# Language-biased top-2 LoRA mixture into a low-rank FFN, residual added

A Trainium2 kernel in raw Bass, and a series of changes to it. Each change is traced through the code, then its result is given.

The kernel first splits each fp32 operand into a high and a low F32R part and multiplies with three products per pair; PE accumulates the product of `W` and `V` over 16 chunks in the four `fin` banks, and ACT and DVE split it into `proj_hi` and `proj_lo`. It then walks 16 token tiles in 8 pairs: `project` writes gate logits, expert rows and part of the latent into `pj`, DVE forms the top-2 gates, and `half_t`, `transpose_gh` and `mix` build the transposed latent in `zt`. The first and last pairs are expanded plainly by `expand`, and the six between use seven block products on sums prepared in `zs` and `tsum`. SP loads and stores, Pool writes the low part of `xt`, builds `tsum` and adds some results, ACT writes high parts and exponentials, and DVE writes low parts, gates and residual sums. Every cross-engine order, and many a same-engine one, rests on counting semaphores, and several buffers (`zh`, `y`, `tsum`, `th`) reuse the memory of finished ones.

## The inputs

The reference program's inputs, by name, type and shape:

~~~text
x: float32 [32, 64, 1024]
itok_B_0_7: int32 [32]
L0_cond_W: float32 [1024, 1024]
L0_cond_Wr: float32 [8, 1024]
L0_cond_A: float32 [8, 16, 1024]
L0_cond_B: float32 [8, 1024, 16]
L0_ffn_U: float32 [1024, 256]
L0_ffn_S: float32 [256]
L0_ffn_V: float32 [1024, 256]
~~~

## The kernel

This version passes the check below.

~~~python
from contextlib import ExitStack
import concourse.bass as bass
from concourse import mybir
F32 = mybir.dt.float32
F32R = mybir.dt.float32r
I32 = mybir.dt.int32
U32 = mybir.dt.uint32
ALU = mybir.AluOpType
ACT = mybir.ActivationFunctionType
LANG_BIAS = 5.0
SCALING = 32.0 / 16.0
def adaln_ffn(nc, xt, x, ids, VW, W, AW, B, U, S, out):
    P = 128
    TILES, _, DC, _ = xt.shape
    D = DC * P
    E = 8
    ER = AW.shape[2] - E
    R = ER // E
    OC, _, HQ = W.shape
    O = OC * P
    RANK = U.shape[1] * P
    MC = RANK // P
    BANK = 512
    HALF = D // BANK
    CPB = BANK // P
    LOG = ER
    Z0 = ER + E
    COLS = ER + E + RANK
    TCOLS = ER + E + P
    MH = HQ // P
    WRING = 4
    XTR = 4
    XR = 6
    GATE_STEPS = 7
    FINS = 4
    assert ER == P and O == D and DC == 2 * MH and RANK * 2 == BANK and COLS <= BANK
    x_v = x.rearrange("(g p) d -> g p d", p=P)
    out_v = out.rearrange("b t d -> (b t) d").rearrange("(g p) d -> g p d", p=P)
    with ExitStack() as ctx:
        def sb(name, shape, dt):
            return ctx.enter_context(nc.sbuf_tensor(name, shape, dt))
        def bank(name):
            return ctx.enter_context(nc.psum_tensor(name, [P, BANK], F32))
        def sem(name):
            return ctx.enter_context(nc.semaphore(name))
        x_all = sb("x_all", [P, XR, D], F32)
        xt_raw = sb("xt_raw", [P, XTR, DC, P], F32)
        xT_hi = sb("xT_hi", [P, XTR, DC, P], F32R)
        xT_lo = sb("xT_lo", [P, XTR, DC, P], F32R)
        vw_raw = sb("vw_raw", [P, OC, RANK + HQ], F32)
        w_raw = sb("w_raw", [P, OC, HQ], F32)
        w_hi = sb("w_hi", [P, WRING, HQ], F32R)
        w_lo = sb("w_lo", [P, WRING, HQ], F32R)
        v_hi = sb("v_hi", [P, OC, RANK], F32R)
        v_lo = sb("v_lo", [P, OC, RANK], F32R)
        aw_raw = sb("aw_raw", [P, DC, ER + E], F32)
        b_hi = sb("b_hi", [P, OC, ER], F32R)
        b_lo = sb("b_lo", [P, OC, ER], F32R)
        proj_hi = sb("proj_hi", [P, DC, COLS], F32R)
        proj_lo = sb("proj_lo", [P, DC, COLS], F32R)
        us_hi = sb("us_hi", [P, MC, O], F32R)
        us_lo = sb("us_lo", [P, MC, O], F32R)
        s_col = sb("s_col", [P, MC], F32)
        bv_hi = sb("bv_hi", [P, RANK], F32R)
        bv_lo = sb("bv_lo", [P, RANK], F32R)
        ident = sb("ident", [P, P], F32)
        zeros = sb("zeros", [P, P], F32R)
        ids_i = sb("ids_i", [P, TILES], I32)
        ids_f = sb("ids_f", [P, TILES], F32)
        iota_e = sb("iota_e", [P, E], F32)
        target = sb("target", [P, TILES, E], F32)
        logit = sb("logit", [P, E], F32)
        top = sb("top", [P, 8], F32)
        top_i = sb("top_i", [P, 8], U32)
        dtop = sb("dtop", [P, 2], F32)
        etop = sb("etop", [P, 2], F32)
        esum = sb("esum", [P, 1], F32)
        rsum = sb("rsum", [P, 1], F32)
        chosen = sb("chosen", [P, 2, E], F32)
        pick = sb("pick", [P, 2, E], F32)
        gate = sb("gate", [P, E], F32)
        gh = sb("gh", [P, 2, ER], F32)
        ghT_hi = sb("ghT_hi", [P, 2 * P], F32R)
        ghT_lo = sb("ghT_lo", [P, 2 * P], F32R)
        z_sb = sb("z_sb", [P, 2, P], F32)
        zs = sb("zs", [P, 5, P], F32)
        zh = w_hi[:, :, :].rearrange("p c n -> p (c n)")[:, 0:2 * 7 * P].rearrange("p (q j n) -> p q j n", q=2, j=7)
        zl = w_lo[:, :, :].rearrange("p c n -> p (c n)")[:, 0:2 * 7 * P].rearrange("p (q j n) -> p q j n", q=2, j=7)
        w_flat = w_raw[:, :, :].rearrange("p c n -> p (c n)")
        b_raw = w_flat[:, 0:OC * ER].rearrange("p (c n) -> p c n", c=OC)
        u_raw = w_flat[:, OC * ER:OC * ER + MC * O].rearrange("p (m o) -> p m o", m=MC)
        y = vw_raw[:, :, :].rearrange("p c n -> p (c n)")[:, 0:MC * O].rearrange("p (m o) -> p m o", m=MC)
        tsum = vw_raw[:, :, :].rearrange("p c n -> p (c n)")[:, MC * O:2 * MC * O].rearrange("p (j n) -> p j n", n=BANK)
        ups = vw_raw[:, :, :].rearrange("p c n -> p (c n)")[:, 2 * MC * O:2 * MC * O + 3 * BANK].rearrange(
            "p (j n) -> p j n", n=BANK)
        th = v_hi[:, :, :].rearrange("p c n -> p (c n)").rearrange("p (j n) -> p j n", n=BANK)
        tl = v_lo[:, :, :].rearrange("p c n -> p (c n)").rearrange("p (j n) -> p j n", n=BANK)
        pj = [bank("pj0"), bank("pj1")]
        fin = [bank(f"fin{n}") for n in range(FINS)]
        gt = bank("gt")
        zt = bank("zt")
        gt_both = gt[:, 0:2 * P]
        bv_ps = gt[:, RANK:2 * RANK]
        zt_v = zt[:, :].rearrange("p (m t n) -> p m t n", m=MC, t=2)
        vw_load = [sem(f"vw_load{k}") for k in range(OC)]
        vw_rest_load = sem("vw_rest_load")
        w_load = [sem(f"w_load{k}") for k in range(OC)]
        aw_load = sem("aw_load")
        b_load = sem("b_load")
        u_load = sem("u_load")
        s_load = sem("s_load")
        ids_load = sem("ids_load")
        xt_load = [sem(f"xt_load{j}") for j in range(XTR)]
        x_load = [sem(f"x_load{j}") for j in range(XR)]
        stored = [sem(f"stored{j}") for j in range(XR)]
        act_warm = sem("act_warm")
        const = sem("const")
        setup = sem("setup")
        w_hi_done = sem("w_hi_done")
        w_first_hi = sem("w_first_hi")
        w_lo_done = sem("w_lo_done")
        v_hi_done = sem("v_hi_done")
        v_lo_done = sem("v_lo_done")
        w_used = sem("w_used")
        aw_hi = sem("aw_hi")
        aw_lo = sem("aw_lo")
        b_hi_done = sem("b_hi_done")
        b_lo_done = sem("b_lo_done")
        p_ready = sem("p_ready")
        p_hi = sem("p_hi")
        p_lo = sem("p_lo")
        us_hi_done = sem("us_hi_done")
        us_lo_done = sem("us_lo_done")
        bv_done = sem("bv_done")
        bv_hi_done = sem("bv_hi_done")
        bv_lo_done = sem("bv_lo_done")
        xt_hi = sem("xt_hi")
        xt_lo = sem("xt_lo")
        pj_done = sem("pj_done")
        xt_used = sem("xt_used")
        gate_step = sem("gate_step")
        dtop_ready = sem("dtop_ready")
        exp_done = sem("exp_done")
        gh_done = sem("gh_done")
        gt_done = sem("gt_done")
        gt_hi = sem("gt_hi")
        gt_lo = sem("gt_lo")
        z_copied = sem("z_copied")
        zt_done = sem("zt_done")
        x22_copied = sem("x22_copied")
        sums_done = sem("sums_done")
        za_hi = sem("za_hi")
        za_lo = sem("za_lo")
        zb_hi = sem("zb_hi")
        zb_lo = sem("zb_lo")
        y_done = sem("y_done")
        tsum_done = sem("tsum_done")
        th_done = sem("th_done")
        tl_done = sem("tl_done")
        prod = sem("prod")
        u_copied = sem("u_copied")
        fin_read = sem("fin_read")
        side_add = sem("side_add")
        end_prod = sem("end_prod")
        end_read = sem("end_read")
        LAST = TILES - 1
        PAIRS = TILES // 2
        FAST = PAIRS - 2
        HEAD_PRODS = 2 * HALF
        PRODS = 7
        READS = 6
        ADDS = 3
        bank_a, bank_b, bank_c, bank_d = fin
        def w_chunk(i):
            return vw_raw[:, i // 2, RANK:RANK + HQ] if i % 2 == 0 else w_raw[:, i // 2, :]
        block = ctx.enter_context(nc.Block())
        @block.sync
        def _(sp):
            def load_w(k):
                sp.dma_start(w_raw[:, k, :], W[k, :, :]).then_inc(w_load[k], 16)
            def load_xt(t):
                if t >= XTR:
                    sp.wait_ge(xt_lo, t - XTR + 1)
                sp.dma_start(xt_raw[:, t % XTR, :, :], xt[t, :, :, :]).then_inc(xt_load[t % XTR], 16)
            def load_x(t):
                if t >= XR:
                    sp.wait_ge(stored[t % XR], 16 * (t // XR))
                sp.dma_start(x_all[:, t % XR, :], x_v[t, :, :]).then_inc(x_load[t % XR], 16)
            def store_head(t):
                sp.wait_ge(end_read, HALF * t + HALF)
                sp.dma_start(out_v[t, :, :], x_all[:, t % XR, :]).then_inc(stored[t % XR], 16)
            def store_pair(p):
                sp.wait_ge(fin_read, READS * (p - 1) + 6)
                sp.dma_start(out_v[2 * p, :, :], x_all[:, (2 * p) % XR, :]).then_inc(stored[(2 * p) % XR], 16)
                sp.wait_ge(side_add, ADDS * (p - 1) + 3)
                sp.dma_start(out_v[2 * p + 1, :, :], x_all[:, (2 * p + 1) % XR, :]).then_inc(stored[(2 * p + 1) % XR], 16)
            first = RANK + P
            sp.dma_start(vw_raw[:, 0, 0:first], VW[0, :, 0:first]).then_inc(vw_load[0], 16)
            load_w(0)
            load_w(1)
            for k in range(2, OC):
                sp.dma_start(vw_raw[:, k, :], VW[k, :, :]).then_inc(vw_load[k], 16)
                load_w(k)
                if k == 2:
                    sp.dma_start(ids_i[:, :], ids).then_inc(ids_load, 16)
                if k == 4:
                    sp.dma_start(aw_raw[:, :, :], AW).then_inc(aw_load, 16)
                if k == 5:
                    load_xt(0)
                if k == 6:
                    sp.wait_ge(w_lo_done, 4)
                    sp.dma_start(b_raw, B).then_inc(b_load, 16)
            for t in range(1, XTR):
                load_xt(t)
            sp.dma_start(s_col[:, :], S).then_inc(s_load, 16)
            sp.wait_ge(w_lo_done, 12)
            sp.dma_start(u_raw, U).then_inc(u_load, 16)
            for t in range(XR):
                load_x(t)
            for p in range(PAIRS):
                if 2 * p >= XR:
                    load_x(2 * p)
                    load_x(2 * p + 1)
                if 2 * p + XTR < TILES:
                    load_xt(2 * p + XTR)
                    load_xt(2 * p + 1 + XTR)
                if p == 2:
                    store_head(0)
                    store_head(1)
                if p >= 3:
                    store_pair(p - 2)
            p = PAIRS - 2
            sp.wait_ge(fin_read, READS * (p - 1) + 4)
            sp.dma_start(out_v[2 * p, :, 0:BANK], x_all[:, (2 * p) % XR, 0:BANK]).then_inc(stored[(2 * p) % XR], 16)
            sp.wait_ge(fin_read, READS * (p - 1) + 5)
            sp.wait_ge(side_add, ADDS * (p - 1) + 3)
            sp.dma_start(out_v[2 * p + 1, :, :], x_all[:, (2 * p + 1) % XR, :]).then_inc(stored[(2 * p + 1) % XR], 16)
            sp.wait_ge(fin_read, READS * (p - 1) + 6)
            sp.dma_start(out_v[2 * p, :, BANK:D], x_all[:, (2 * p) % XR, BANK:D]).then_inc(stored[(2 * p) % XR], 16)
            for n in range(5):
                t, lo, hi = ((LAST - 1, 0, BANK), (LAST - 1, BANK, D), (LAST, 0, BANK),
                             (LAST, BANK, BANK + BANK // 2), (LAST, BANK + BANK // 2, D))[n]
                sp.wait_ge(end_read, HEAD_PRODS + n + 1)
                sp.dma_start(out_v[t, :, lo:hi], x_all[:, t % XR, lo:hi]).then_inc(stored[t % XR], 16)
            for j in range(XR):
                n = len(range(j, TILES, XR)) + (2 if j == LAST % XR else 1 if j in ((LAST - 1) % XR, (LAST - 3) % XR) else 0)
                sp.wait_ge(stored[j], 16 * n)
        @block.gpsimd
        def _(pool):
            nc.gpsimd.memset(zeros[:, :].bitcast(F32), 0.0).then_inc(const, 1)
            nc.gpsimd.memset(ident[:, :], 0.0).then_inc(const, 1)
            pool.wait_ge(const, 2)
            nc.gpsimd.affine_select(out=ident[:, :], in_=ident[:, :], compare_op=ALU.not_equal, fill=1.0,
                                    base=0, pattern=[[-1, P]], channel_multiplier=1).then_inc(const, 1)
            for e in range(E):
                nc.gpsimd.memset(iota_e[:, e:e + 1], float(e)).then_inc(const, 1)
            def split_x(t):
                pool.wait_ge(xt_hi, t + 1)
                nc.gpsimd.tensor_sub(xT_lo[:, t % XTR, :, :], xt_raw[:, t % XTR, :, :],
                                     xT_hi[:, t % XTR, :, :].bitcast(F32)).then_inc(xt_lo, 1)
            def make_tsum(j):
                if j == 1:
                    pool.wait_ge(tsum_done, 1)
                if j == 3:
                    pool.wait_ge(tsum_done, 2)
                a, b = ((y[:, 0, BANK:], y[:, 0, 0:BANK]), (y[:, 1, BANK:], tsum[:, 0, :]),
                        (y[:, 1, BANK:], y[:, 0, BANK:]), (y[:, 1, 0:BANK], tsum[:, 1, :]))[j]
                nc.gpsimd.tensor_sub(tsum[:, j, :], a, b).then_inc(tsum_done, 1)
            def side(t, n, j):
                cols = slice(n * BANK, (n + 1) * BANK)
                pool.wait_ge(x_load[t % XR], 16 * (t // XR + 1))
                nc.gpsimd.tensor_add(x_all[:, t % XR, cols], x_all[:, t % XR, cols], ups[:, j, :]).then_inc(side_add, 1)
            split_x(0)
            split_x(1)
            split_x(2)
            pool.wait_ge(gh_done, 2)
            split_x(3)
            pool.wait_ge(y_done, 2)
            for j in range(4):
                make_tsum(j)
            for p in range(1, PAIRS):
                if p < PAIRS - 1:
                    pool.wait_ge(gh_done, 2 * p + 2)
                    split_x(2 * p + 2)
                    split_x(2 * p + 3)
                if p >= 2:
                    pool.wait_ge(fin_read, READS * (p - 2) + 1)
                    side(2 * p - 1, 0, 1)
                    side(2 * p - 2, 1, 1)
                    pool.wait_ge(fin_read, READS * (p - 2) + 3)
                    side(2 * p - 1, 1, 2)
        @block.tensor
        def _(pe):
            def triple(dst, l_hi, l_lo, r_hi, r_lo, first, last, shared=False):
                nc.tensor.matmul(dst, l_hi, r_hi, start=first, stop=False, skip_group_check=shared)
                nc.tensor.matmul(dst, l_hi, r_lo, start=False, stop=False, skip_group_check=shared)
                return nc.tensor.matmul(dst, l_lo, r_hi, start=False, stop=last, skip_group_check=shared)
            def p_dst(h, m):
                j = MH * h + m
                return fin[j // 2][:, RANK * (j % 2):RANK * (j % 2 + 1)]
            def p_first():
                last = None
                pe.wait_ge(v_hi_done, 1)
                for m in range(MH):
                    if m == 0:
                        pe.wait_ge(w_first_hi, 1)
                    if m == 1:
                        pe.wait_ge(w_hi_done, 1)
                    cols = slice(m * P, (m + 1) * P)
                    nc.tensor.matmul(p_dst(0, m), w_hi[:, 0, cols], v_hi[:, 0, :], start=False, stop=False,
                                     skip_group_check=True)
                pe.wait_ge(v_lo_done, 1)
                for m in range(MH):
                    cols = slice(m * P, (m + 1) * P)
                    nc.tensor.matmul(p_dst(0, m), w_hi[:, 0, cols], v_lo[:, 0, :], start=False, stop=False,
                                     skip_group_check=True)
                pe.wait_ge(w_lo_done, 1)
                for m in range(MH):
                    cols = slice(m * P, (m + 1) * P)
                    last = nc.tensor.matmul(p_dst(0, m), w_lo[:, 0, cols], v_hi[:, 0, :], start=False, stop=True,
                                            skip_group_check=True)
                last.then_inc(w_used, 1)
            def p_chunk(i):
                k, h = divmod(i, 2)
                pe.wait_ge(w_lo_done, i + 1)
                if h == 0:
                    pe.wait_ge(v_lo_done, k + 1)
                for m in range(MH):
                    cols = slice(m * P, (m + 1) * P)
                    last = triple(p_dst(h, m), w_hi[:, i % WRING, cols], w_lo[:, i % WRING, cols],
                                  v_hi[:, k, :], v_lo[:, k, :], False, True, shared=True)
                    if k == OC - 1 and m % 2 == 1:
                        last.then_inc(p_ready, 1)
                if k < OC - 1:
                    last.then_inc(w_used, 1)
            def project(t):
                q, r = t % 2, t % XTR
                pe.wait_ge(xt_lo, t + 1)
                if t >= 2:
                    pe.wait_ge(gh_done, t - 1)
                    pe.wait_ge(z_copied, t - 1)
                for k in range(DC):
                    if t == 0 and k == 0:
                        pe.wait_ge(aw_lo, 1)
                    if t == 0 and k % 2 == 0:
                        pe.wait_ge(p_lo, k // 2 + 1)
                    last = triple(pj[q][:, 0:TCOLS], xT_hi[:, r, k, :], xT_lo[:, r, k, :],
                                  proj_hi[:, k, 0:TCOLS], proj_lo[:, k, 0:TCOLS], k == 0, k == DC - 1)
                    if t == 2 and k == MH:
                        mix(0)
                last.then_inc(pj_done, 1)
            def half_t(p):
                r = (2 * p) % XTR
                dst = zt_v[:, 1, :, :]
                for k in range(DC):
                    last = triple(dst, proj_hi[:, k, TCOLS:COLS], proj_lo[:, k, TCOLS:COLS],
                                  xT_hi[:, r:r + 2, k, :], xT_lo[:, r:r + 2, k, :], k == 0, False, shared=True)
                    if k == 2:
                        pe.wait_ge(z_copied, 2 * p + 2)
                        for t in range(2):
                            nc.tensor.matmul(zt_v[:, 0, t, :], z_sb[:, t, :], ident[:, :], start=False, stop=False,
                                             is_transpose=True, skip_group_check=True)
                last.then_inc(xt_used, 1)
            def zt_free(p):
                if p >= 1:
                    pe.wait_ge(za_lo, p)
                if p == 1:
                    pe.wait_ge(zb_lo, 1)
                if p >= 2:
                    pe.wait_ge(sums_done, 4 * (p - 1))
            def transpose_gh(p):
                pe.wait_ge(gh_done, 2 * p + 2)
                if p >= 1:
                    pe.wait_ge(gt_lo, p)
                for t in range(2):
                    last = nc.tensor.transpose(gt[:, t * P:(t + 1) * P], gh[:, t, :], ident[:, :])
                last.then_inc(gt_done, 1)
            def mix(p):
                if p == 0:
                    pe.wait_ge(bv_lo_done, 1)
                pe.wait_ge(gt_lo, p + 1)
                for m in range(MC):
                    cols = slice(m * P, (m + 1) * P)
                    last = triple(zt[:, 2 * m * P:2 * (m + 1) * P], bv_hi[:, cols], bv_lo[:, cols],
                                  ghT_hi[:, :], ghT_lo[:, :], False, True, shared=True)
                last.then_inc(zt_done, 1)
            def product(p, dst, x, y_hi, y_lo, first, last):
                q = p % 2
                triple(dst[:, :], zh[:, q, x, :], zl[:, q, x, :], y_hi, y_lo, first, last, shared=True).then_inc(prod, 1)
            def us(m, n):
                cols = slice(n * BANK, (n + 1) * BANK)
                return us_hi[:, m, cols], us_lo[:, m, cols]
            def t_of(j):
                return th[:, j, :], tl[:, j, :]
            def free_bank(p, end_count, read_count):
                if p == 1:
                    pe.wait_ge(end_read, end_count)
                else:
                    pe.wait_ge(fin_read, READS * (p - 2) + read_count)
            def p1(p):
                pe.wait_ge(za_lo, p + 1)
                free_bank(p, 1, 4)
                product(p, bank_a, 0, *us(0, 0), True, False)
            def p6(p):
                pe.wait_ge(zb_lo, p + 1)
                free_bank(p, 2, 1)
                product(p, bank_b, 4, *t_of(1), True, True)
            def p7(p):
                free_bank(p, 3, 5)
                product(p, bank_c, 5, *t_of(2), True, False)
            def p5(p):
                free_bank(p, 4, 6)
                product(p, bank_d, 3, *t_of(0), True, False)
            def p2(p):
                pe.wait_ge(u_copied, p)
                product(p, bank_a, 1, *us(1, 0), False, True)
            def p4(p):
                pe.wait_ge(fin_read, READS * (p - 1) + 2)
                product(p, bank_c, 2, *t_of(3), False, True)
            def p3(p):
                pe.wait_ge(fin_read, READS * (p - 1) + 3)
                product(p, bank_d, 6, *us(1, 1), False, True)
            def first_part(p):
                if p == 1:
                    pe.wait_ge(tl_done, 2)
                p1(p)
                p6(p)
                p7(p)
                p5(p)
                p2(p)
            def second_part(p):
                p4(p)
                p3(p)
            def expand(q, dst, x, lo, hi):
                for m in range(MC):
                    last = triple(dst[:, 0:hi - lo], zh[:, q, x + m, :], zl[:, q, x + m, :],
                                  us_hi[:, m, lo:hi], us_lo[:, m, lo:hi], m == 0, m == MC - 1)
                last.then_inc(end_prod, 1)
            def make_bv():
                pe.wait_ge(b_lo_done, 1)
                for c in range(OC):
                    last = triple(bv_ps, b_hi[:, c, :], b_lo[:, c, :], v_hi[:, c, :], v_lo[:, c, :],
                                  c == 0, c == OC - 1)
                last.then_inc(bv_done, 1)
            pe.wait_ge(const, 1)
            zero_row = zeros[:, :].rearrange("p (o n) -> p o n", o=1).to_broadcast([P, CPB, P])
            for n in range(7):
                nc.tensor.matmul(fin[n % FINS][:, :].rearrange("p (c n) -> p c n", c=CPB), zeros[:, :],
                                 zero_row, start=True, stop=True)
            p_first()
            for i in range(1, 2 * OC):
                p_chunk(i)
            pe.wait_ge(const, 3)
            project(0)
            make_bv()
            project(1)
            half_t(0)
            transpose_gh(0)
            for p in range(1, PAIRS):
                project(2 * p)
                if p >= 3:
                    second_part(p - 2)
                project(2 * p + 1)
                if p == 1:
                    pe.wait_ge(us_lo_done, MC)
                    pe.wait_ge(za_lo, 1)
                    expand(0, bank_a, 0, 0, BANK)
                    expand(0, bank_b, 0, BANK, D)
                    pe.wait_ge(zb_lo, 1)
                    expand(0, bank_c, MC, 0, BANK)
                    expand(0, bank_d, MC, BANK, D)
                else:
                    first_part(p - 1)
                transpose_gh(p)
                zt_free(p)
                half_t(p)
                mix(p)
            p = PAIRS - 2
            q = (PAIRS - 1) % 2
            second_part(p)
            pe.wait_ge(za_lo, PAIRS)
            pe.wait_ge(fin_read, READS * (p - 1) + 1)
            expand(q, bank_b, 0, 0, BANK)
            pe.wait_ge(fin_read, READS * (p - 1) + 4)
            expand(q, bank_a, 0, BANK, D)
            pe.wait_ge(zb_lo, PAIRS)
            pe.wait_ge(fin_read, READS * (p - 1) + 5)
            expand(q, bank_c, MC, 0, BANK)
            pe.wait_ge(fin_read, READS * (p - 1) + 6)
            expand(q, bank_d, MC, BANK, BANK + BANK // 2)
            pe.wait_ge(end_read, HEAD_PRODS + 1)
            expand(q, bank_b, MC, BANK + BANK // 2, D)
        @block.scalar
        def _(act):
            def split_w(i):
                k, h = divmod(i, 2)
                if i == 0:
                    act.wait_ge(vw_rest_load, 16)
                    nc.scalar.copy(w_hi[:, 0, P:HQ], w_chunk(0)[:, P:HQ]).then_inc(w_hi_done, 1)
                    return
                if h == 1:
                    act.wait_ge(w_load[k], 16)
                if i >= WRING:
                    act.wait_ge(w_used, i - WRING + 1)
                nc.scalar.copy(w_hi[:, i % WRING, :], w_chunk(i)).then_inc(w_hi_done, 1)
            def split_v(k):
                act.wait_ge(vw_load[k], 16)
                nc.scalar.copy(v_hi[:, k, :], vw_raw[:, k, 0:RANK]).then_inc(v_hi_done, 1)
            def split_p(b):
                act.wait_ge(p_ready, b + 1)
                nc.scalar.copy(proj_hi[:, 2 * b:2 * b + 2, Z0:COLS],
                               fin[b][:, :].rearrange("p (c n) -> p c n", c=2)).then_inc(p_hi, 1)
            def split_x(t):
                act.wait_ge(xt_load[t % XTR], 16 * (t // XTR + 1))
                if t >= XTR:
                    act.wait_ge(xt_used, (t - XTR) // 2 + 1)
                nc.scalar.copy(xT_hi[:, t % XTR, :, :], xt_raw[:, t % XTR, :, :]).then_inc(xt_hi, 1)
            def split_us(m):
                nc.scalar.copy(us_hi[:, m, :], y[:, m, :]).then_inc(us_hi_done, 1)
            def make_y(m):
                nc.scalar.activation(y[:, m, :], u_raw[:, m, :], ACT.Copy, scale=s_col[:, m:m + 1]).then_inc(y_done, 1)
            def split_t(b):
                act.wait_ge(tsum_done, 2 * b + 2)
                nc.scalar.copy(th[:, 2 * b:2 * b + 2, :], tsum[:, 2 * b:2 * b + 2, :]).then_inc(th_done, 1)
            def zh_free(p):
                if p == 2:
                    act.wait_ge(end_prod, HEAD_PRODS)
                if p >= 3:
                    act.wait_ge(prod, PRODS * (p - 2))
            def split_za(p):
                act.wait_ge(zt_done, p + 1)
                zh_free(p)
                nc.scalar.copy(zh[:, p % 2, 0:MC, :], zt_v[:, :, 0, :]).then_inc(za_hi, 1)
            def split_zb_plain(p):
                act.wait_ge(za_lo, p + 1)
                nc.scalar.copy(zh[:, p % 2, MC:2 * MC, :], zt_v[:, :, 1, :]).then_inc(zb_hi, 1)
            def copy_x22(p):
                if p >= 2:
                    act.wait_ge(zb_lo, p)
                nc.scalar.copy(zs[:, 0, :], zt_v[:, 1, 1, :]).then_inc(x22_copied, 1)
            def split_zb(p):
                act.wait_ge(sums_done, 4 * (p - 1) + 4)
                nc.scalar.copy(zh[:, p % 2, 2:7, :], zs[:, :, :]).then_inc(zb_hi, 1)
            def copy_u(p):
                act.wait_ge(prod, PRODS * (p - 1) + 1)
                if p >= 2:
                    act.wait_ge(fin_read, READS * (p - 2) + 1)
                nc.scalar.copy(ups[:, 0, :], bank_a[:, :]).then_inc(u_copied, 1)
            def split_gh(p):
                act.wait_ge(gt_done, p + 1)
                nc.scalar.copy(ghT_hi[:, :], gt_both).then_inc(gt_hi, 1)
            def copy_z(t):
                act.wait_ge(gate_step, GATE_STEPS * t + 1)
                nc.scalar.copy(z_sb[:, t % 2, :], pj[t % 2][:, Z0:TCOLS]).then_inc(z_copied, 1)
            def exp_top(s):
                act.wait_ge(dtop_ready, s + 1)
                nc.scalar.activation(etop[:, :], dtop[:, :], ACT.Exp, accum_out=esum[:, :]).then_inc(exp_done, 1)
            def pair(p):
                split_za(p - 1)
                if p == 1:
                    split_zb_plain(0)
                else:
                    copy_x22(p - 1)
                    split_zb(p - 1)
                copy_z(2 * p)
                exp_top(2 * p)
                if p < PAIRS - 1:
                    split_x(2 * p + 2)
                if p == 1:
                    split_t(0)
                copy_z(2 * p + 1)
                exp_top(2 * p + 1)
                if p >= 2:
                    copy_u(p - 1)
                if p < PAIRS - 1:
                    split_x(2 * p + 3)
                if p == 1:
                    split_t(1)
                split_gh(p)
            first = RANK + P
            act.dma_start(vw_raw[:, 0, first:], VW[0, :, first:]).then_inc(vw_rest_load, 16)
            act.dma_start(vw_raw[:, 1, :], VW[1, :, :]).then_inc(vw_load[1], 16)
            act.wait_ge(const, 3 + E)
            nc.scalar.activation(esum[:, :], iota_e[:, 0:1], ACT.Exp).then_inc(act_warm, 1)
            act.wait_ge(act_warm, 1)
            for i in range(2 * OC):
                if i % 2 == 0:
                    split_v(i // 2)
                split_w(i)
                if i == OC:
                    act.wait_ge(aw_load, 16)
                    nc.scalar.copy(proj_hi[:, :, 0:Z0], aw_raw[:, :, :]).then_inc(aw_hi, 1)
                if i == OC + 2:
                    split_x(0)
                if i == OC + 4:
                    act.wait_ge(b_load, 16)
                    nc.scalar.copy(b_hi[:, :, :], b_raw).then_inc(b_hi_done, 1)
                if i == OC + 6:
                    split_x(1)
            for b in range(FINS):
                split_p(b)
            copy_z(0)
            exp_top(0)
            split_x(2)
            act.wait_ge(bv_done, 1)
            nc.scalar.activation(bv_hi[:, :], bv_ps, ACT.Copy, scale=SCALING).then_inc(bv_hi_done, 1)
            act.wait_ge(s_load, 16)
            act.wait_ge(u_load, 16)
            make_y(0)
            copy_z(1)
            exp_top(1)
            make_y(1)
            split_x(3)
            act.wait_ge(y_done, 2)
            split_gh(0)
            split_us(0)
            split_us(1)
            for p in range(1, PAIRS):
                pair(p)
            split_za(PAIRS - 1)
            split_zb_plain(PAIRS - 1)
        @block.vector
        def _(dve):
            def split_w(i):
                if i == 0:
                    dve.wait_ge(w_first_hi, 1)
                dve.wait_ge(w_hi_done, i + 1)
                nc.vector.tensor_sub(w_lo[:, i % WRING, :], w_chunk(i),
                                     w_hi[:, i % WRING, :].bitcast(F32)).then_inc(w_lo_done, 1)
            def split_v(k):
                dve.wait_ge(v_hi_done, k + 1)
                nc.vector.tensor_sub(v_lo[:, k, :], vw_raw[:, k, 0:RANK], v_hi[:, k, :].bitcast(F32)).then_inc(v_lo_done, 1)
            def split_p(b):
                dve.wait_ge(p_hi, b + 1)
                nc.vector.tensor_sub(proj_lo[:, 2 * b:2 * b + 2, Z0:COLS],
                                     fin[b][:, :].rearrange("p (c n) -> p c n", c=2),
                                     proj_hi[:, 2 * b:2 * b + 2, Z0:COLS].bitcast(F32)).then_inc(p_lo, 1)
            def split_us(m):
                dve.wait_ge(us_hi_done, m + 1)
                nc.vector.tensor_sub(us_lo[:, m, :], y[:, m, :], us_hi[:, m, :].bitcast(F32)).then_inc(us_lo_done, 1)
            def make_target():
                dve.wait_ge(ids_load, 16)
                dve.wait_ge(const, 3 + E)
                nc.vector.tensor_copy(ids_f[:, :], ids_i[:, :]).then_inc(setup, 1)
                dve.wait_ge(setup, 1)
                nc.vector.tensor_tensor(
                    target[:, :, :],
                    ids_f[:, :].rearrange("p (t o) -> p t o", o=1).to_broadcast([P, TILES, E]),
                    iota_e[:, :].rearrange("p (o e) -> p o e", o=1).to_broadcast([P, TILES, E]),
                    ALU.is_equal).then_inc(setup, 1)
            def gates_top(s):
                q = s % 2
                n = GATE_STEPS * s
                dve.wait_ge(pj_done, s + 1)
                nc.vector.scalar_tensor_tensor(logit[:, :], target[:, s, :], LANG_BIAS, pj[q][:, LOG:LOG + E],
                                               ALU.mult, ALU.add).then_inc(gate_step, 1)
                nc.vector.drain()
                nc.vector.max(top[:, :], logit[:, :]).then_inc(gate_step, 1)
                nc.vector.drain()
                nc.vector.tensor_scalar(dtop[:, :], top[:, 0:2], top[:, 0:1], None, ALU.subtract).then_inc(dtop_ready, 1)
                nc.vector.max_index(top_i[:, :], top[:, :], logit[:, :]).then_inc(gate_step, 1)
                dve.wait_ge(gate_step, n + 3)
                nc.vector.tensor_tensor(chosen[:, :, :],
                                        iota_e[:, :].rearrange("p (o e) -> p o e", o=1).to_broadcast([P, 2, E]),
                                        top_i[:, 0:2].rearrange("p (j o) -> p j o", o=1).to_broadcast([P, 2, E]),
                                        ALU.is_equal).then_inc(gate_step, 1)
            def gates_apply(s):
                q = s % 2
                n = GATE_STEPS * s
                dve.wait_ge(exp_done, s + 1)
                nc.vector.reciprocal(rsum[:, :], esum[:, :]).then_inc(gate_step, 1)
                dve.wait_ge(gate_step, n + 4)
                nc.vector.tensor_tensor(pick[:, :, :], chosen[:, :, :],
                                        etop[:, :].rearrange("p (j o) -> p j o", o=1).to_broadcast([P, 2, E]),
                                        ALU.mult).then_inc(gate_step, 1)
                dve.wait_ge(gate_step, n + 6)
                nc.vector.tensor_add(gate[:, :], pick[:, 0, :], pick[:, 1, :]).then_inc(gate_step, 1)
                dve.wait_ge(gate_step, n + 7)
                nc.vector.scalar_tensor_tensor(gh[:, q, :].rearrange("p (e r) -> p e r", e=E),
                                               pj[q][:, 0:ER].rearrange("p (e r) -> p e r", e=E), rsum[:, :],
                                               gate[:, :].rearrange("p (e o) -> p e o", o=1).to_broadcast([P, E, R]),
                                               ALU.mult, ALU.mult).then_inc(gh_done, 1)
            def split_gh(p):
                dve.wait_ge(gt_hi, p + 1)
                nc.vector.tensor_sub(ghT_lo[:, :], gt_both, ghT_hi[:, :].bitcast(F32)).then_inc(gt_lo, 1)
            def split_t(b):
                dve.wait_ge(th_done, b + 1)
                nc.vector.tensor_sub(tl[:, 2 * b:2 * b + 2, :], tsum[:, 2 * b:2 * b + 2, :],
                                     th[:, 2 * b:2 * b + 2, :].bitcast(F32)).then_inc(tl_done, 1)
            def split_za(p):
                dve.wait_ge(za_hi, p + 1)
                if 1 <= p < PAIRS - 1:
                    dve.wait_ge(x22_copied, p)
                nc.vector.tensor_sub(zl[:, p % 2, 0:MC, :], zt_v[:, :, 0, :],
                                     zh[:, p % 2, 0:MC, :].bitcast(F32)).then_inc(za_lo, 1)
            def split_zb_plain(p):
                dve.wait_ge(zb_hi, p + 1)
                nc.vector.tensor_sub(zl[:, p % 2, MC:2 * MC, :], zt_v[:, :, 1, :],
                                     zh[:, p % 2, MC:2 * MC, :].bitcast(F32)).then_inc(zb_lo, 1)
            def sums(p):
                n = 4 * (p - 1)
                nc.vector.tensor_add(zs[:, 1, :], zt_v[:, 0, 1, :], zs[:, 0, :]).then_inc(sums_done, 1)
                dve.wait_ge(sums_done, n + 1)
                nc.vector.tensor_sub(zs[:, 2, :], zs[:, 1, :], zt_v[:, 0, 0, :]).then_inc(sums_done, 1)
                dve.wait_ge(sums_done, n + 2)
                nc.vector.tensor_sub(zs[:, 3, :], zs[:, 0, :], zs[:, 2, :]).then_inc(sums_done, 1)
                nc.vector.tensor_sub(zs[:, 4, :], zt_v[:, 1, 0, :], zs[:, 2, :]).then_inc(sums_done, 1)
            def split_zb(p):
                dve.wait_ge(zb_hi, p + 1)
                nc.vector.tensor_sub(zl[:, p % 2, 2:7, :], zs[:, :, :],
                                     zh[:, p % 2, 2:7, :].bitcast(F32)).then_inc(zb_lo, 1)
            def up(p, j):
                if j == 1:
                    dve.wait_ge(u_copied, p)
                dve.wait_ge(prod, PRODS * (p - 1) + j + 1)
                if p >= 2:
                    dve.wait_ge(side_add, ADDS * (p - 2) + 1 + j)
                if j == 2:
                    dve.wait_ge(fin_read, READS * (p - 1) + 1)
                nc.vector.tensor_add(ups[:, j, :], (bank_b if j == 1 else bank_c)[:, :], ups[:, j - 1, :]).then_inc(fin_read, 1)
            def residual(p, src, after, t, n):
                cols = slice(n * BANK, (n + 1) * BANK)
                dve.wait_ge(x_load[t % XR], 16 * (t // XR + 1))
                dve.wait_ge(prod, PRODS * (p - 1) + after)
                nc.vector.tensor_add(x_all[:, t % XR, cols], src[:, :], x_all[:, t % XR, cols]).then_inc(fin_read, 1)
            def xb1(p):
                residual(p, bank_d, 4, 2 * p + 1, 1)
            def xa0(p):
                residual(p, bank_a, 5, 2 * p, 0)
            def xb0(p):
                dve.wait_ge(side_add, ADDS * (p - 1) + 1)
                residual(p, bank_c, 6, 2 * p + 1, 0)
            def xa1(p):
                dve.wait_ge(side_add, ADDS * (p - 1) + 2)
                residual(p, bank_d, 7, 2 * p, 1)
            def residual_end(n, src, t, lo, hi):
                dve.wait_ge(x_load[t % XR], 16 * (t // XR + 1))
                dve.wait_ge(end_prod, n + 1)
                nc.vector.tensor_add(x_all[:, t % XR, lo:hi], src[:, 0:hi - lo], x_all[:, t % XR, lo:hi]).then_inc(end_read, 1)
            def pair(p):
                split_za(p - 1)
                if p == 1:
                    split_zb_plain(0)
                    split_us(0)
                    split_us(1)
                else:
                    sums(p - 1)
                    split_zb(p - 1)
                if p >= 3:
                    xb0(p - 2)
                    xa1(p - 2)
                gates_top(2 * p)
                gates_apply(2 * p)
                gates_top(2 * p + 1)
                gates_apply(2 * p + 1)
                if p == 1:
                    residual_end(0, bank_a, 0, 0, BANK)
                    residual_end(1, bank_b, 0, BANK, D)
                    split_t(0)
                    residual_end(2, bank_c, 1, 0, BANK)
                    residual_end(3, bank_d, 1, BANK, D)
                    split_gh(p)
                    split_t(1)
                else:
                    up(p - 1, 1)
                    up(p - 1, 2)
                    xb1(p - 1)
                    xa0(p - 1)
                    split_gh(p)
            dve.wait_ge(vw_load[0], 16)
            nc.vector.tensor_copy(w_hi[:, 0, 0:P], w_chunk(0)[:, 0:P]).then_inc(w_first_hi, 1)
            for i in range(2 * OC):
                if i % 2 == 0:
                    split_v(i // 2)
                split_w(i)
                if i == OC - 2:
                    make_target()
                if i == OC:
                    dve.wait_ge(aw_hi, 1)
                    nc.vector.tensor_sub(proj_lo[:, :, 0:Z0], aw_raw[:, :, :],
                                         proj_hi[:, :, 0:Z0].bitcast(F32)).then_inc(aw_lo, 1)
            dve.wait_ge(b_hi_done, 1)
            nc.vector.tensor_sub(b_lo[:, :, :], b_raw, b_hi[:, :, :].bitcast(F32)).then_inc(b_lo_done, 1)
            for b in range(FINS):
                split_p(b)
            dve.wait_ge(setup, 2)
            gates_top(0)
            gates_apply(0)
            dve.wait_ge(bv_hi_done, 1)
            nc.vector.scalar_tensor_tensor(bv_lo[:, :], bv_ps, SCALING, bv_hi[:, :].bitcast(F32),
                                           ALU.mult, ALU.subtract).then_inc(bv_lo_done, 1)
            gates_top(1)
            gates_apply(1)
            split_gh(0)
            for p in range(1, PAIRS):
                pair(p)
            p = PAIRS - 2
            split_za(PAIRS - 1)
            xb0(p)
            split_zb_plain(PAIRS - 1)
            xa1(p)
            residual_end(HEAD_PRODS, bank_b, LAST - 1, 0, BANK)
            residual_end(HEAD_PRODS + 1, bank_a, LAST - 1, BANK, D)
            residual_end(HEAD_PRODS + 2, bank_c, LAST, 0, BANK)
            residual_end(HEAD_PRODS + 3, bank_d, LAST, BANK, BANK + BANK // 2)
            residual_end(HEAD_PRODS + 4, bank_b, LAST, BANK + BANK // 2, D)
def kernel(**inputs):
    import numpy as np
    import concourse.bacc as bacc
    from concourse.bass_utils import run_bass_kernel_spmd
    P = 128
    x = np.ascontiguousarray(inputs["x"])
    NB, SEQ, D = x.shape
    TILES, DC = NB * SEQ // P, D // P
    A, Wr, B, U, S, V = (np.asarray(inputs[n]) for n in
                         ("L0_cond_A", "L0_cond_Wr", "L0_cond_B", "L0_ffn_U", "L0_ffn_S", "L0_ffn_V"))
    E, R, _ = A.shape
    O, RANK = V.shape
    OC = O // P
    W = np.asarray(inputs["L0_cond_W"]).reshape(P, OC, D)
    x2 = x.reshape(NB * SEQ, D)
    laid = {
        "xt": x2.reshape(TILES, P, DC, P).transpose(0, 3, 2, 1),
        "x": x2,
        "ids": np.repeat(np.asarray(inputs["itok_B_0_7"]), SEQ).reshape(TILES, P).T,
        "VW": np.concatenate([V.reshape(P, OC, RANK), W[:, :, :D // 2]], axis=2).transpose(1, 0, 2),
        "W": W[:, :, D // 2:].transpose(1, 0, 2),
        "AW": np.concatenate([A.reshape(E * R, D).T, Wr.T], axis=1).reshape(DC, P, E * R + E).transpose(1, 0, 2),
        "B": B.reshape(E, P, O // P, R).transpose(1, 2, 0, 3).reshape(P, O // P, E * R),
        "U": U.reshape(O, RANK // P, P).transpose(2, 1, 0),
        "S": S.reshape(RANK // P, P).T,
    }
    nc = bacc.Bacc("TRN2", target_bir_lowering=False, num_devices=1)
    arrays, args = {}, []
    for name, a in laid.items():
        a = np.ascontiguousarray(a)
        arrays["in_" + name] = a
        args.append(nc.dram_tensor("in_" + name, a.shape, mybir.dt.from_np(a.dtype), kind="ExternalInput").ap())
    out = nc.dram_tensor("out", x.shape, F32, kind="ExternalOutput")
    adaln_ffn(nc, *args, out.ap())
    result = run_bass_kernel_spmd(nc, [arrays], core_ids=[0])
    return result.results[0]["out"]
~~~

## The check

Each version is built for the chip and then run in the instruction-level simulator with its race detector on. The run must end, and the outputs must be finite and agree with the reference within bounds. A version can fail by a data race (a PSUM bank conflict among them), a semaphore race, a deadlock, NaN or inf, wrong values, a read of memory that it has not written, or a refusal by the build. The simulator fills memory that was never written with NaN and refuses most reads of bytes that still belong to an earlier tile.

## Change 1, to the kernel above

This one passes the check and is taken as given; a later change starts from it.

~~~diff
--- before.py
+++ after.py
@@ -273,9 +273,8 @@
             split_x(0)
             split_x(1)
             split_x(2)
-            pool.wait_ge(gh_done, 2)
+            pool.wait_ge(us_lo_done, MC)
             split_x(3)
-            pool.wait_ge(y_done, 2)
             for j in range(4):
                 make_tsum(j)
             for p in range(1, PAIRS):
@@ -442,11 +441,10 @@
                     last = triple(bv_ps, b_hi[:, c, :], b_lo[:, c, :], v_hi[:, c, :], v_lo[:, c, :],
                                   c == 0, c == OC - 1)
                 last.then_inc(bv_done, 1)
-            pe.wait_ge(const, 1)
-            zero_row = zeros[:, :].rearrange("p (o n) -> p o n", o=1).to_broadcast([P, CPB, P])
+            zero_cols = nc.const_aps.tensor(0.0, [P, P], F32).bitcast(F32R)
+            zero_row = nc.const_aps.tensor(0.0, [P, BANK], F32).bitcast(F32R)
             for n in range(7):
-                nc.tensor.matmul(fin[n % FINS][:, :].rearrange("p (c n) -> p c n", c=CPB), zeros[:, :],
-                                 zero_row, start=True, stop=True)
+                nc.tensor.matmul(fin[n % FINS][:, :], zero_cols, zero_row, start=True, stop=True)
             p_first()
             for i in range(1, 2 * OC):
                 p_chunk(i)
~~~

## Change 2, on top of change 1

~~~diff
--- before.py
+++ after.py
@@ -64,7 +64,6 @@
         bv_hi = sb("bv_hi", [P, RANK], F32R)
         bv_lo = sb("bv_lo", [P, RANK], F32R)
         ident = sb("ident", [P, P], F32)
-        zeros = sb("zeros", [P, P], F32R)
         ids_i = sb("ids_i", [P, TILES], I32)
         ids_f = sb("ids_f", [P, TILES], F32)
         iota_e = sb("iota_e", [P, E], F32)
@@ -247,9 +246,8 @@
                 sp.wait_ge(stored[j], 16 * n)
         @block.gpsimd
         def _(pool):
-            nc.gpsimd.memset(zeros[:, :].bitcast(F32), 0.0).then_inc(const, 1)
             nc.gpsimd.memset(ident[:, :], 0.0).then_inc(const, 1)
-            pool.wait_ge(const, 2)
+            pool.wait_ge(const, 1)
             nc.gpsimd.affine_select(out=ident[:, :], in_=ident[:, :], compare_op=ALU.not_equal, fill=1.0,
                                     base=0, pattern=[[-1, P]], channel_multiplier=1).then_inc(const, 1)
             for e in range(E):
@@ -578,7 +576,7 @@
             first = RANK + P
             act.dma_start(vw_raw[:, 0, first:], VW[0, :, first:]).then_inc(vw_rest_load, 16)
             act.dma_start(vw_raw[:, 1, :], VW[1, :, :]).then_inc(vw_load[1], 16)
-            act.wait_ge(const, 3 + E)
+            act.wait_ge(const, 2 + E)
             nc.scalar.activation(esum[:, :], iota_e[:, 0:1], ACT.Exp).then_inc(act_warm, 1)
             act.wait_ge(act_warm, 1)
             for i in range(2 * OC):
@@ -600,19 +598,20 @@
             copy_z(0)
             exp_top(0)
             split_x(2)
-            act.wait_ge(bv_done, 1)
-            nc.scalar.activation(bv_hi[:, :], bv_ps, ACT.Copy, scale=SCALING).then_inc(bv_hi_done, 1)
             act.wait_ge(s_load, 16)
             act.wait_ge(u_load, 16)
             make_y(0)
+            act.wait_ge(bv_done, 1)
+            nc.scalar.activation(bv_hi[:, :], bv_ps, ACT.Copy, scale=SCALING).then_inc(bv_hi_done, 1)
+            act.wait_ge(y_done, 1)
+            split_us(0)
+            make_y(1)
             copy_z(1)
             exp_top(1)
-            make_y(1)
+            act.wait_ge(y_done, 2)
+            split_us(1)
             split_x(3)
-            act.wait_ge(y_done, 2)
             split_gh(0)
-            split_us(0)
-            split_us(1)
             for p in range(1, PAIRS):
                 pair(p)
             split_za(PAIRS - 1)
@@ -638,7 +637,7 @@
                 nc.vector.tensor_sub(us_lo[:, m, :], y[:, m, :], us_hi[:, m, :].bitcast(F32)).then_inc(us_lo_done, 1)
             def make_target():
                 dve.wait_ge(ids_load, 16)
-                dve.wait_ge(const, 3 + E)
+                dve.wait_ge(const, 2 + E)
                 nc.vector.tensor_copy(ids_f[:, :], ids_i[:, :]).then_inc(setup, 1)
                 dve.wait_ge(setup, 1)
                 nc.vector.tensor_tensor(
@@ -739,8 +738,6 @@
                 split_za(p - 1)
                 if p == 1:
                     split_zb_plain(0)
-                    split_us(0)
-                    split_us(1)
                 else:
                     sums(p - 1)
                     split_zb(p - 1)
@@ -754,10 +751,10 @@
                 if p == 1:
                     residual_end(0, bank_a, 0, 0, BANK)
                     residual_end(1, bank_b, 0, BANK, D)
-                    split_t(0)
                     residual_end(2, bank_c, 1, 0, BANK)
                     residual_end(3, bank_d, 1, BANK, D)
                     split_gh(p)
+                    split_t(0)
                     split_t(1)
                 else:
                     up(p - 1, 1)
@@ -787,8 +784,10 @@
             dve.wait_ge(bv_hi_done, 1)
             nc.vector.scalar_tensor_tensor(bv_lo[:, :], bv_ps, SCALING, bv_hi[:, :].bitcast(F32),
                                            ALU.mult, ALU.subtract).then_inc(bv_lo_done, 1)
+            split_us(0)
             gates_top(1)
             gates_apply(1)
+            split_us(1)
             split_gh(0)
             for p in range(1, PAIRS):
                 pair(p)
~~~

The `zeros` buffer and its memset go, `const` waits on three engines drop by one, and `bv_hi`, `split_us` and `split_t(0)` change places in the ACT and DVE streams. Two things are to be checked: whether every wait on `const`, PE's included, still covers `ident` or `iota_e`, and whether the new ACT and DVE orders leave no cycle among `bv_hi_done`, `us_hi_done`, `gate_step` and `exp_done`.

`const` now receives one increment from the memset of `ident`, one from `affine_select` and eight from `iota_e`, ten in all. `2 + E` is ten, so ACT and DVE wait for all of them. PE still waits for three. The Trainium skill (GPSIMD Engine Reference) states that each core works through Pool's instructions in order and that one completes only when all eight cores are done, so three includes `affine_select`. The opening matmuls of the version it starts from no longer read `zeros`.

ACT issues `bv_hi`, `split_us(0)`, `make_y(1)`, `copy_z(1)`, `exp_top(1)`, `split_us(1)`. DVE issues `bv_lo`, `split_us(0)`, `gates_top(1)`, `gates_apply(1)`, `split_us(1)`. `us_hi_done` reaches 1 before ACT's `copy_z(1)`, which waits for `gate_step` of 8, the first increment of `gates_top(1)`. `gates_apply(1)` waits for `exp_done` of 2, and `us_hi_done` of 2 follows that `exp_top(1)`. No wait points forward.

`split_t(0)` now follows `split_gh(1)`, whose `gt_hi` does not depend on `tl`. `tl_done` still reaches 2 with both halves written.

Verdict: it passes the check.

Result: the version passed the check.

## Change 3, on top of change 2

~~~diff
--- before.py
+++ after.py
@@ -446,7 +446,7 @@
             p_first()
             for i in range(1, 2 * OC):
                 p_chunk(i)
-            pe.wait_ge(const, 3)
+            pe.wait_ge(const, 2)
             project(0)
             make_bv()
             project(1)
@@ -579,8 +579,10 @@
             act.wait_ge(const, 2 + E)
             nc.scalar.activation(esum[:, :], iota_e[:, 0:1], ACT.Exp).then_inc(act_warm, 1)
             act.wait_ge(act_warm, 1)
+            act.wait_ge(vw_load[0], 16)
+            nc.scalar.copy(w_hi[:, 0, 0:P], w_chunk(0)[:, 0:P]).then_inc(w_first_hi, 1)
             for i in range(2 * OC):
-                if i % 2 == 0:
+                if i % 2 == 0 and i > 0:
                     split_v(i // 2)
                 split_w(i)
                 if i == OC:
@@ -763,7 +765,7 @@
                     xa0(p - 1)
                     split_gh(p)
             dve.wait_ge(vw_load[0], 16)
-            nc.vector.tensor_copy(w_hi[:, 0, 0:P], w_chunk(0)[:, 0:P]).then_inc(w_first_hi, 1)
+            nc.vector.tensor_copy(v_hi[:, 0, :], vw_raw[:, 0, 0:RANK]).then_inc(v_hi_done, 1)
             for i in range(2 * OC):
                 if i % 2 == 0:
                     split_v(i // 2)
~~~

DVE now writes `v_hi[:, 0, :]` and ACT the first columns of `w_hi`, while PE's wait on `const` before `project(0)` drops to two. Two things are to be checked: whether a `const` of two means that `ident` is complete, and whether each count of `v_hi_done`, now incremented by DVE and ACT, identifies the chunk of `v_hi` that its waiter reads.

Pool's memset of `ident` raises `const` to 1, `pool.wait_ge(const, 1)` holds `affine_select` until then, and `affine_select` raises it to 2. The `iota_e` memsets come after it; each core takes them in order, and an instruction completes only when every core has finished. A `const` of two therefore means a complete `ident`.

`v_hi_done` now has two producers: DVE's `tensor_copy` for chunk 0, and ACT's `split_v(1)` to `split_v(7)`. ACT reaches `split_v(1)` at `i` = 2 after waits on `const`, `act_warm`, `vw_load[0]`, `vw_rest_load`, `w_load[0]` and `vw_load[1]`. DVE raises none of these, so nothing orders ACT's increment after DVE's copy or after DVE's wait for one in `split_v(0)`.

Let ACT finish `v_hi[:, 1, :]` first. The count is 1, and DVE's `split_v(0)` may read `v_hi[:, 0, :]` before the copy just ahead of it has landed; program order on DVE does not make that read safe. `pe.wait_ge(v_hi_done, 1)` in `p_first` is equally open. A count of one names either chunk, which is a semaphore race.

Verdict: it fails with a semaphore race.

Result: the version failed with a semaphore race.

~~~text
SemaphoreRace: Activation (I-1547) increments semaphore 144:v_hi_done from 1 to 2 and is not ordered after DVE (I-1814)'s wait for it >= 1, which can be met by DVE (I-1812) (incremented it to 1) and also by this update: on hardware the wait may pass after either.
~~~

## Change 4, on top of change 2

~~~diff
--- before.py
+++ after.py
@@ -446,7 +446,7 @@
             p_first()
             for i in range(1, 2 * OC):
                 p_chunk(i)
-            pe.wait_ge(const, 3)
+            pe.wait_ge(const, 2)
             project(0)
             make_bv()
             project(1)
@@ -751,6 +751,7 @@
                 if p == 1:
                     residual_end(0, bank_a, 0, 0, BANK)
                     residual_end(1, bank_b, 0, BANK, D)
+                    split_t(0)
                     residual_end(2, bank_c, 1, 0, BANK)
                     residual_end(3, bank_d, 1, BANK, D)
                     split_gh(p)
~~~

PE's wait on `const` before `project(0)` drops to two, and a call of `split_t(0)` is added between `residual_end` calls in DVE's first `pair`. Two things are to be checked: whether a `tl_done` of two means that all four blocks of `tl` are written and final when `first_part(1)` starts, and whether a `const` of two means that `ident` is complete.

In the version it starts from, `pair(1)` on DVE ends with `split_t(0)` and `split_t(1)` after `split_gh(p)`. Both calls remain, and a third now stands after `residual_end(1, ...)`. DVE therefore writes `tl[:, 0:2, :]` twice. Between the two writes it waits for `x_load[1]`, for `end_prod` of 3 and 4, raised by PE's `expand`, and `gt_hi` of 2, which goes back to `gh_done` of 4. None of them depends on the first `split_t(0)`, and `th_done` of 1 is already met. Nothing ties the second write to the first one's completion: a data race on `tl`, which lies in `v_lo`.

There is also a miscount. `tl_done` reaches 2 at the repeated `split_t(0)`, so that count no longer says that `split_t(1)` has written `tl[:, 2, :]`. `first_part(1)` is still held by its waits for `za_lo` and `zb_lo` of 2, whose increments come behind `split_t(1)` in DVE's stream. The two writes carry equal values and alone would not harm a chip.

`const` of two is sound: `affine_select` waits for the memset's 1 and gives 2, ahead of the `iota_e` memsets.

Verdict: it fails with a data race.

Result: the version failed with a data race.

~~~text
RaceCondition: Single-core race (core 0)
WRITE(v_lo) without proper synchronization with prior op WRITE(v_lo) which is DVE instruction #78, but this WRITE is only synchronized with DVE instructions through #75.
Prior Instruction I-1967 : DVE TensorTensor wait:S[th_done]>=1 out=[dt.float32r@v_lo_set:[[2048, 128], [1, 1024]]] in=[dt.float32@vw_raw_set+2048:[[6144, 128], [1, 1024]], dt.float32@v_hi_set:[[2048, 128], [1, 1024]]] op=AluOpType.subtract  update:S[tl_done]++1
Current Instruction I-1977 : DVE TensorTensor wait:S[th_done]>=1 out=[dt.float32r@v_lo_set:[[2048, 128], [1, 1024]]] in=[dt.float32@vw_raw_set+2048:[[6144, 128], [1, 1024]], dt.float32@v_hi_set:[[2048, 128], [1, 1024]]] op=AluOpType.subtract  update:S[tl_done]++1
~~~

## Change 5, to the kernel above

~~~diff
--- before.py
+++ after.py
@@ -550,7 +550,7 @@
                 act.wait_ge(gt_done, p + 1)
                 nc.scalar.copy(ghT_hi[:, :], gt_both).then_inc(gt_hi, 1)
             def copy_z(t):
-                act.wait_ge(gate_step, GATE_STEPS * t + 1)
+                act.wait_ge(pj_done, t + 1)
                 nc.scalar.copy(z_sb[:, t % 2, :], pj[t % 2][:, Z0:TCOLS]).then_inc(z_copied, 1)
             def exp_top(s):
                 act.wait_ge(dtop_ready, s + 1)
~~~

`copy_z` now waits on `pj_done` for its tile instead of on the first `gate_step` increment of that tile. Two things are to be checked: whether ACT's read of `pj[t % 2]` is kept apart from DVE's reads of the same PSUM bank, and whether `pj_done` implies that PE has finished the transposes reading the `z_sb` slot that `copy_z` overwrites.

`project(t)` raises `pj_done` to `t + 1`. DVE's `gates_top(t)` waits for that count and reads `pj[q][:, LOG:LOG + E]`, columns 128 to 135. `copy_z(t)` now waits for the same count and reads `pj[t % 2][:, Z0:TCOLS]`, columns 136 to 263. The replaced wait, `GATE_STEPS * t + 1`, was met only when DVE's logit instruction had finished; `pj_done` says nothing about it.

For `t` = 0, one increment releases both engines, and each reads all 128 partitions of bank `pj0`. The Trainium skill (PSUM — Partial Sum Buffer) says that two engines may not access one bank within the same quadrant at once, reads included and whatever the columns. The reads are unordered, so the bank conflict is real and on a chip can corrupt data. DVE's later read in `gates_apply` is safe, since it waits for `exp_done`, issued behind `copy_z`.

The `z_sb` slot holds. `half_t(p)` reads both slots and stands before `project(2 * p + 2)` in PE's stream, and matmuls complete in program order, so `pj_done` of `2 * p + 3` covers it.

Verdict: it fails with a data race.

Result: the version failed with a data race.

~~~text
PsumBankConflict: PSUM bank conflict (core 0): Activation READ(pj0) and the earlier DVE READ(pj0) both use PSUM bank 0, partitions 0-31, and nothing orders them: the earlier instruction is DVE instruction #34 and engine Activation is only synchronized with DVE instructions through #33. Two engines may not access one 2048-byte PSUM bank within the same 32-partition quadrant at the same time, reads included and whether or not their bytes overlap (here partitions 0-127 on DVE and 0-127 on Activation): the bank is one single-ported RAM per partition and the hardware does not arbitrate. On trn2 the NEFF runs to completion and NRT reports TRAINIUM_NC_ERROR_TYPE_PSUM_COLLISION (NRT_EXEC_COMPLETED_WITH_ERR, code 1004), a colliding read can return corrupted data and a colliding Activation or DVE write is mostly dropped; measured for every pairing of a PE write, an Activation read or write and a DVE read or write in one block, clean across quadrants and across banks. Order the two with a semaphore wait, or put them on different banks. (neuron-cc's scheduler fences such pairs, in a pass concourse does not run; Tile serializes the accesses to each PSUM bank.)
[cut]
~~~

## Change 6, to the kernel above

~~~diff
--- before.py
+++ after.py
@@ -689,8 +689,6 @@
                                      th[:, 2 * b:2 * b + 2, :].bitcast(F32)).then_inc(tl_done, 1)
             def split_za(p):
                 dve.wait_ge(za_hi, p + 1)
-                if 1 <= p < PAIRS - 1:
-                    dve.wait_ge(x22_copied, p)
                 nc.vector.tensor_sub(zl[:, p % 2, 0:MC, :], zt_v[:, :, 0, :],
                                      zh[:, p % 2, 0:MC, :].bitcast(F32)).then_inc(za_lo, 1)
             def split_zb_plain(p):
@@ -699,6 +697,7 @@
                                      zh[:, p % 2, MC:2 * MC, :].bitcast(F32)).then_inc(zb_lo, 1)
             def sums(p):
                 n = 4 * (p - 1)
+                dve.wait_ge(x22_copied, p)
                 nc.vector.tensor_add(zs[:, 1, :], zt_v[:, 0, 1, :], zs[:, 0, :]).then_inc(sums_done, 1)
                 dve.wait_ge(sums_done, n + 1)
                 nc.vector.tensor_sub(zs[:, 2, :], zs[:, 1, :], zt_v[:, 0, 0, :]).then_inc(sums_done, 1)
~~~

DVE's wait on `x22_copied` moves from `split_za` to the start of `sums`. Two things are to be checked: whether `zt_free` still implies that `copy_x22` has finished reading `zt` before `half_t` and `mix` write it again, and whether DVE's read of `zt` in `split_za` is kept apart from ACT's read of the same PSUM bank in `copy_x22`.

`zt_free(p)` for `p` of 2 and above waits for `sums_done` of `4 * (p - 1)`, the last increment of `sums(p - 1)`. `sums(p - 1)` now starts with a wait for `x22_copied` of `p - 1`, which `copy_x22(p - 1)` raises. The count therefore still implies that ACT has finished that read of `zt` before `half_t` and `mix` write the bank again.

In `pair(2)` ACT issues `split_za(1)`, which raises `za_hi` to 2, and then `copy_x22(1)`, which for `p` = 1 has no wait and reads `zt_v[:, 1, 1, :]`. DVE's `split_za(1)` now waits only for `za_hi` of 2 and then reads `zt_v[:, :, 0, :]`. That increment belongs to ACT's earlier copy, so both engines may read at once, each over 128 partitions of the one bank `zt`.

The columns differ, but the Trainium skill (PSUM — Partial Sum Buffer) forbids two engines in one bank and quadrant at once, reads against reads included. The moved wait comes after `split_za`, too late for this read. The reads are unordered, and on a chip they can return wrong data.

Verdict: it fails with a data race.

Result: the version failed with a data race.

~~~text
PsumBankConflict: PSUM bank conflict (core 0): DVE READ(zt) and the earlier Activation READ(zt) both use PSUM bank 7, partitions 0-31, and nothing orders them: the earlier instruction is Activation instruction #60 and engine DVE is only synchronized with Activation instructions through #59. Two engines may not access one 2048-byte PSUM bank within the same 32-partition quadrant at the same time, reads included and whether or not their bytes overlap (here partitions 0-127 on Activation and 0-127 on DVE): the bank is one single-ported RAM per partition and the hardware does not arbitrate. On trn2 the NEFF runs to completion and NRT reports TRAINIUM_NC_ERROR_TYPE_PSUM_COLLISION (NRT_EXEC_COMPLETED_WITH_ERR, code 1004), a colliding read can return corrupted data and a colliding Activation or DVE write is mostly dropped; measured for every pairing of a PE write, an Activation read or write and a DVE read or write in one block, clean across quadrants and across banks. Order the two with a semaphore wait, or put them on different banks. (neuron-cc's scheduler fences such pairs, in a pass concourse does not run; Tile serializes the accesses to each PSUM bank.)
[cut]
~~~
